# A change to a kernel

A Trainium2 kernel in raw Bass for eight cores. Each change is traced through the code before it is run; then its result is given, and at the end why.

## The reference

~~~python
import numpy as np
import jax
import jax.numpy as jnp
def _softmax(x, axis=-1):
    return jax.nn.softmax(x, axis=axis)
def _gelu(x):
    return jax.nn.gelu(x, approximate=True)
def _silu(x):
    return jax.nn.silu(x)
def _sigmoid(x):
    return jax.nn.sigmoid(x)
def _layernorm(x, axis=-1, eps=1e-05):
    m = jnp.mean(x, axis=axis, keepdims=True)
    v = jnp.var(x, axis=axis, keepdims=True)
    return (x - m) / jnp.sqrt(v + eps)
def _scatter_add(tgt, idx, src, axis=0):
    return tgt.at[idx].add(src)
def _segment_sum(src, seg, n):
    return jax.ops.segment_sum(src, seg, n)
kernel_name = 'mk_flamingo_gated_d1_seqx_r2_74310a'
def setup_inputs(seed: int=0):
    np.random.seed(seed)
    _w = jnp.asarray
    def _rec_inputs():
        import jax
        import jax.numpy as jnp
        _rk = jax.random.key(seed)
        x = -0.0005207 + 1.001 * jax.random.normal(jax.random.fold_in(_rk, 1), (16, 512, 512), jnp.float32)
        _lenS = 512 - jax.random.randint(jax.random.fold_in(_rk, 7), (16,), 0, max(1, 512 // 4) + 1, jnp.int32)
        _lenS2 = 512 - jax.random.randint(jax.random.fold_in(_rk, 8), (16,), 0, max(1, 512 // 4) + 1, jnp.int32)
        _ctx_1024P = jax.random.normal(jax.random.fold_in(_rk, 11), (16, 16, 512), jnp.float32)
        _ctx_1024c = jax.random.dirichlet(jax.random.fold_in(_rk, 511), 0.3 * jnp.ones((16,), jnp.float32), (16, 512))
        _ctx_1024t = jnp.einsum('bsk,bkd->bsd', _ctx_1024c, _ctx_1024P)
        _ctx_1024t = _ctx_1024t * jax.lax.rsqrt(jnp.mean(jnp.square(_ctx_1024t)) + 1e-12) * 0.953939
        ctx_1024 = -0.000514642 + 1.00011 * (_ctx_1024t + 0.3 * jax.random.normal(jax.random.fold_in(_rk, 611), (16, 512, 512), jnp.float32))
        _g = jax.random.normal(jax.random.fold_in(_rk, 9001), (2, 1), jnp.float32)
        _g = jnp.sign(_g) * jnp.maximum(jnp.abs(_g), 1.0) + (_g == 0) * 1.0
        g_xattn = _g[0]
        g_ffn = _g[1]
        return (x, ctx_1024, g_xattn, g_ffn)
    x, ctx_1024, g_xattn, g_ffn = _rec_inputs()
    def _L0_xattn_setup():
        import jax, jax.numpy as jnp
        import numpy as np
        HEADS = 16
        LOCAL_ATTN_CTX = 128
        NEG = -1000000000.0
        def _split_heads(x, h):
            B, N, D = x.shape
            return x.reshape(B, N, h, D // h).transpose(0, 2, 1, 3)
        def _local_mask(n, ctx):
            idx = jnp.arange(n)
            return (jnp.abs(idx[:, None] - idx[None, :]) <= ctx).astype(jnp.float32)
        key = jax.random.key(seed)
        kq, kk, kv = jax.random.split(key, 3)
        B, N, D = (1, 1024, 512)
        q = jax.random.normal(kq, (B, N, D), dtype=jnp.float32)
        k = jax.random.normal(kk, (B, N, D), dtype=jnp.float32)
        v = jax.random.normal(kv, (B, N, D), dtype=jnp.float32)
        return {'q': q, 'k': k, 'v': v}
    _L0_xattn_all = _L0_xattn_setup()
    _L0_xattn_in = {k: v for k, v in _L0_xattn_all.items() if k in ()}
    del _L0_xattn_all
    def _L0_ffn_setup():
        import jax, jax.numpy as jnp
        import numpy as np
        EXP_W, MAN_W = (4, 3)
        EXP_MAC, MAN_MAC = (5, 10)
        B, S, D = (8, 1024, 512)
        H = 4 * D
        def float_quantize(x, exp, man):
            bias = 2 ** (exp - 1) - 1
            min_exp = 1 - bias
            max_val = (2.0 - 2.0 ** (-man)) * 2.0 ** bias
            ax = jnp.abs(x)
            e = jnp.floor(jnp.log2(jnp.where(ax > 0, ax, 1.0)))
            e = jnp.maximum(e, float(min_exp))
            scale = jnp.exp2(e - man)
            q = jnp.round(x / scale) * scale
            q = jnp.where(jnp.abs(q) > max_val, jnp.sign(x) * jnp.inf, q)
            return jnp.where(ax == 0, x, q)
        key = jax.random.key(seed)
        k = jax.random.split(key, 5)
        return {'x': jax.random.normal(k[0], (B, S, D), dtype=jnp.float32), 'w1': jax.random.normal(k[1], (H, D), dtype=jnp.float32) * 0.02, 'b1': jax.random.normal(k[2], (H,), dtype=jnp.float32) * 0.02, 'w2': jax.random.normal(k[3], (D, H), dtype=jnp.float32) * 0.02, 'b2': jax.random.normal(k[4], (D,), dtype=jnp.float32) * 0.02}
    _L0_ffn_all = _L0_ffn_setup()
    _L0_ffn_in = {k: v for k, v in _L0_ffn_all.items() if k in ('w1', 'b1', 'w2', 'b2')}
    del _L0_ffn_all
    return {'x': x, 'ctx_1024': ctx_1024, 'g_xattn': g_xattn, 'g_ffn': g_ffn, 'L0_ffn_w1': _L0_ffn_in['w1'], 'L0_ffn_b1': _L0_ffn_in['b1'], 'L0_ffn_w2': _L0_ffn_in['w2'], 'L0_ffn_b2': _L0_ffn_in['b2']}
def reference(x, ctx_1024, g_xattn, g_ffn, L0_ffn_w1, L0_ffn_b1, L0_ffn_w2, L0_ffn_b2):
    import jax
    import jax.numpy as jnp
    def _L0_xattn_ref(q, k, v):
        import jax, jax.numpy as jnp
        import numpy as np
        HEADS = 16
        LOCAL_ATTN_CTX = 128
        NEG = -1000000000.0
        def _split_heads(x, h):
            B, N, D = x.shape
            return x.reshape(B, N, h, D // h).transpose(0, 2, 1, 3)
        def _local_mask(n, ctx):
            idx = jnp.arange(n)
            return (jnp.abs(idx[:, None] - idx[None, :]) <= ctx).astype(jnp.float32)
        B, N, D = q.shape
        qh = _split_heads(q, HEADS)
        kh = _split_heads(k, HEADS)
        vh = _split_heads(v, HEADS)
        dh = D // HEADS
        scale = 1.0 / np.sqrt(dh).astype(np.float32)
        mask = _local_mask(N, LOCAL_ATTN_CTX)
        w = jnp.einsum('bhnd,bhmd->bhnm', qh, kh) * scale
        w = w * mask + NEG * (1.0 - mask)
        w = jax.nn.softmax(w, axis=-1)
        a = jnp.einsum('bhnm,bhmd->bhnd', w, vh)
        return a.transpose(0, 2, 1, 3).reshape(B, N, D)
    def _L0_ffn_ref(x, w1, b1, w2, b2):
        import jax, jax.numpy as jnp
        import numpy as np
        EXP_W, MAN_W = (4, 3)
        EXP_MAC, MAN_MAC = (5, 10)
        B, S, D = (8, 1024, 512)
        H = 4 * D
        def float_quantize(x, exp, man):
            bias = 2 ** (exp - 1) - 1
            min_exp = 1 - bias
            max_val = (2.0 - 2.0 ** (-man)) * 2.0 ** bias
            ax = jnp.abs(x)
            e = jnp.floor(jnp.log2(jnp.where(ax > 0, ax, 1.0)))
            e = jnp.maximum(e, float(min_exp))
            scale = jnp.exp2(e - man)
            q = jnp.round(x / scale) * scale
            q = jnp.where(jnp.abs(q) > max_val, jnp.sign(x) * jnp.inf, q)
            return jnp.where(ax == 0, x, q)
        h = jax.nn.relu(jnp.einsum('bsd,hd->bsh', x, w1) + b1)
        hq = float_quantize(h, EXP_W, MAN_W)
        wq = float_quantize(w2, EXP_W, MAN_W)
        bq = float_quantize(b2, EXP_MAC, MAN_MAC)
        out = jnp.einsum('bsh,dh->bsd', hq, wq) + bq
        out = float_quantize(out, EXP_MAC, MAN_MAC)
        return out
    x = x + jnp.tanh(g_xattn[0]) * _L0_xattn_ref(_layernorm(x, axis=-1), ctx_1024, ctx_1024)
    x = x + jnp.tanh(g_ffn[0]) * _L0_ffn_ref(_layernorm(x, axis=-1), L0_ffn_w1, L0_ffn_b1, L0_ffn_w2, L0_ffn_b2)
    return x
_drawn_inputs = setup_inputs
def setup_inputs(seed=0):
    import zlib
    import numpy as np
    out = dict(_drawn_inputs(seed))
    spreads = {}
    factors = {'L0_ffn_b1': 4.816, 'L0_ffn_b2': 3.718}
    for name, (base, spread) in spreads.items():
        noise = np.random.default_rng([zlib.crc32(name.encode()), seed]).standard_normal(out[name].shape)
        drawn = base * np.exp(spread * noise) if base else spread * noise
        out[name] = jnp.asarray(drawn.astype(out[name].dtype))
    for name, factor in factors.items():
        out[name] = (out[name] * factor).astype(out[name].dtype)
    return out
~~~

## The kernel

This version passes the check below. Parts that the changes do not touch are left out, as marked.

~~~python
from contextlib import ExitStack
import numpy as np
import concourse.bass as bass
from concourse import mybir
ALU = mybir.AluOpType
ACT = mybir.ActivationFunctionType
F32 = mybir.dt.float32
BF16 = mybir.dt.bfloat16
F16 = mybir.dt.float16
F8 = mybir.dt.float8e4
CORES = 8
P = 128
HEADS = 16
LOCAL = 128
NEG = -1e9
EPS = 1e-5
BLK = 4
DC = 4
GRP = 4
GROUPS = HEADS // GRP
PAIRS = HEADS // 2
HALF = 2
BIG = 3.0e38
ROWS = 3 * (512 // HEADS)
QUERIES = 3
K_DIRECT, Q_DIRECT = 2, 1
PROBS = 3
PE_SUMS = 12
W1_STAGES = 4
W2_PIECES = 16
EXP_LAG = 2
NMAX_LAG = GRP
NMAXT_LAG = GRP + 2
ST_LAG = 8
EXPT_LAG = ST_LAG + 1
SELECT_LAG = EXPT_LAG + GRP - 1
PV_LAG = ST_LAG + 8
ONES_LAG = PV_LAG + 1
PICK_AT = HEADS - GRP + ONES_LAG + 2
SPARE = 3 * P
MAXIMA = slice(512 - P // 2, 512)
LAST_PV = HEADS - GRP + PV_LAG
OUT_COPY_AT = LAST_PV + 1
OUT_AT = LAST_PV + 3
ATTN_AT = OUT_AT
X1_AT = ATTN_AT + 1
STATS2_AT = X1_AT + 1
NORM2_AT = STATS2_AT + 2
XT_AT = NORM2_AT + 1
QT_AT = -20
STATS1_AT, NORM1_AT, Q_HI_AT, Q_LO_AT = QT_AT - 7, QT_AT - 5, QT_AT - 4, QT_AT - 2
KT_AT = -24
K_HI_AT, K_LO_AT = KT_AT - 6, KT_AT - 5
Q_LATER = {1: 11, 2: 8}
FFN_AT = HEADS * (HALF - 1) + XT_AT + 2
FFN1_RATE, FFN2_RATE = 8, 4
WARM_UP = 24
FILLED = range(4, 40)
W1_AT, W1_STEP = 8, 4
W2_AT, W2_STEP = FFN_AT - 4, 2
BULK_AT, BULK_STEP = 16, 8
def window(qb):
    lo, hi = max(0, qb - 1), min(BLK - 1, qb + 1)
    return lo, hi - lo + 1, (lo - qb + 1) * P
def key_due(t, at, blocks):
    return [n for n in range(K_DIRECT, blocks) if t == at + HEADS * n]
def query_due(t, at, blocks):
    return [n for n in range(Q_DIRECT, blocks) if t == at + HEADS * n + Q_LATER.get(n, 0)]
def head(t, lag, blocks):
    s = t - lag
    return [(s // HEADS, s % HEADS, s)] if 0 <= s < HEADS * blocks else []
def unit(t, lag, blocks):
    return [(n, h // GRP, s // GRP) for n, h, s in head(t, lag, blocks) if h % GRP == 0]
def flamingo_block(nc, x, ctx_in, g_xattn, g_ffn, w1t, b1t, w2t, b2, picks, out):
    NB, N, D = x.shape
    FT = w1t.shape[0]
    F = FT * P
    DH = D // HEADS
    SCALE = float(DH) ** -0.5
    BLOCKS = NB * BLK
    HALVES = BLOCKS // HALF
    FFN1_SLOTS = FT * 3 * DC // FFN1_RATE
    FFN2_SLOTS = FT // FFN2_RATE
    FFN_SLOTS = FFN1_SLOTS + HALF * FFN2_SLOTS
    assert N == BLK * P and D == DC * P and F == FT * P and FFN_SLOTS == HALF * HEADS
    def due(t, at):
        return [n for n in range(BLOCKS) if t == HEADS * n + at]
    def ffn1_done_at(s, f):
        return FFN_AT + FFN_SLOTS * s + (3 * DC * (f + 1) - 1) // FFN1_RATE
    def ffn2_done_at(n):
        return FFN_AT + FFN_SLOTS * (n // HALF) + FFN1_SLOTS + FFN2_SLOTS * (n % HALF + 1) - 1
    def sums_on_pe(u):
        return u < PE_SUMS
    def ones_due(t):
        return [u for n, g, u in unit(t, ONES_LAG, BLOCKS) if sums_on_pe(u)]
    def picks_due(t):
        return [n for n in range(BLOCKS) if t == HEADS * n + PICK_AT and sums_on_pe(GROUPS * n)]
    def maxima_due(t, beside_transposed):
        return [(n, g, u) for n, g, u in unit(t, NMAXT_LAG, BLOCKS) if sums_on_pe(u) == beside_transposed]
    T_TILES = [t for t in range(FFN_AT + FFN_SLOTS * HALVES)
               if head(t, ST_LAG, BLOCKS) or ones_due(t) or maxima_due(t, True)]
    S_TILES = [t for t in range(FFN_AT + FFN_SLOTS * HALVES)
               if head(t, 0, BLOCKS) or picks_due(t) or maxima_due(t, False)]
    CLOCK = range(0, FFN_AT + FFN_SLOTS * HALVES + 4)
    with ExitStack() as stack:
        def sb(name, shape, dt):
            return stack.enter_context(nc.sbuf_tensor(name, shape, dt))
        def bank(name):
            return stack.enter_context(nc.psum_tensor(name, [P, 512], F32))
        def sem(name):
            return stack.enter_context(nc.semaphore(name))
        ctx_sb = [sb(f"ctx_sb{b}", [P, BLK, D], F32) for b in range(NB)]
        x1 = [sb(f"x1_{b}", [P, BLK, D], F32) for b in range(NB)]
        norm1 = sb("norm1", [P, D], F32)
        norm2 = sb("norm2", [P, 2, D], F32)
        q_split = sb("q_split", [P, 2, HEADS, 2, DH], F16)
        k_split = sb("k_split", [P, 2, HEADS, 2, DH], F16)
        queries = sb("queries", [P, QUERIES, HEADS, P], F16)
        keys = sb("keys", [P, BLK, HEADS, P], F16)
        packed_k = sb("packed_k", [P, PAIRS, P], F16)
        packed_q = sb("packed_q", [P, PAIRS, P], F16)
        w1_hi = sb("w1_hi", [P, DC, F], F16)
        w1_lo = sb("w1_lo", [P, DC, F], BF16)
        w2_q = sb("w2_q", [P, FT, D], F8)
        xt_hi = sb("xt_hi", [P, DC, 2, HALF, P], F16)
        xt_lo = sb("xt_lo", [P, DC, 2, HALF, P], F16)
        hq = sb("hq", [P, FT, 2, HALF * P], F8)
        masked = sb("masked", [P, 3, 3 * P], F32)
        probs_t = sb("probs_t", [P, PROBS, GRP, 3 * P], F32)
        nmax = sb("nmax", [P, 2, P], F16)
        out_t = sb("out_t", [P, GROUPS * P], F32)
        sums_t = sb("sums_t", [P, GROUPS * P], F32)
        attn = sb("attn", [P, D], F32)
        y16 = sb("y16", [P, HALF, D], F16)
        y = sb("y", [P, HALF, D], F32)
        mask = sb("mask", [P, 3 * P], F32)
        ident = sb("ident", [P, P], F32)
        ident16 = sb("ident16", [P, P], F16)
        ones = sb("ones", [P, DH], F32)
        b1_sb = sb("b1_sb", [P, FT], F32)
        b2_q = sb("b2_q", [P, D], F16)
        gates = sb("gates", [P, 2], F32)
        tg = sb("tg", [P, 2], F32)
        nbias = sb("nbias", [P, BLOCKS * HEADS], F32)
        sums = sb("sums", [P, BLOCKS, HEADS], F32)
        rsum = sb("rsum", [P, HEADS], F32)
        stats1 = sb("stats1", [P, BLOCKS, 6], F32)
        aggr1 = sb("aggr1", [P, BLOCKS, 2], F32)
        veps1 = sb("veps1", [P, BLOCKS], F32)
        rstd1 = sb("rstd1", [P, BLOCKS], F32)
        stats2 = sb("stats2", [P, BLOCKS, 6], F32)
        aggr2 = sb("aggr2", [P, BLOCKS, 2], F32)
        veps2 = sb("veps2", [P, BLOCKS], F32)
        rstd2 = sb("rstd2", [P, BLOCKS], F32)
        mhalf = sb("mhalf", [P, 1], F32)
        s_bank = [bank(f"s_bank{i}") for i in range(2)]
        t_bank = [bank(f"t_bank{i}") for i in range(2)]
        f_bank = [bank(f"f_bank{i}") for i in range(2)]
        o_bank = bank("o_bank")
        m_bank = bank("m_bank")
        consts_ready, small_in = sem("consts_ready"), sem("small_in")
        ones_ready, nmax_ready = sem("ones_ready"), sem("nmax_ready")
        picks_landed = [sem(f"picks_landed{i}") for i in range(BLK)]
        gates_ready, b2_ready = sem("gates_ready"), sem("b2_ready")
        x_landed = [sem(f"x_landed{n}") for n in range(BLOCKS)]
        ctx_landed = [sem(f"ctx_landed{n}") for n in range(BLOCKS)]
        w1_landed = [sem(f"w1_landed{i}") for i in range(W1_STAGES)]
        w2_landed = [sem(f"w2_landed{i}") for i in range(2)]
        w1_hi_done, w1_lo_done, w2_done = sem("w1_hi_done"), sem("w1_lo_done"), sem("w2_done")
        stored = [sem(f"stored{i}") for i in range(HALF)]
        stats1_done, aggr1_done, veps1_done = sem("stats1_done"), sem("aggr1_done"), sem("veps1_done")
        rstd1_done, norm1_done = sem("rstd1_done"), sem("norm1_done")
        q_hi_done, q_lo_done = sem("q_hi_done"), sem("q_lo_done")
        k_hi_done, k_lo_done = sem("k_hi_done"), sem("k_lo_done")
        qT_done, q_even, q_odd = sem("qT_done"), sem("q_even"), sem("q_odd")
        kT_done, k_even, k_odd = sem("kT_done"), sem("k_even"), sem("k_odd")
        k_lo_first, kT_first, k_rows_first = sem("k_lo_first"), sem("kT_first"), sem("k_rows_first")
        q_hi_first, q_lo_first, qT_first = sem("q_hi_first"), sem("q_lo_first"), sem("qT_first")
        q_rows_first = sem("q_rows_first")
        k_even_first, k_odd_first = sem("k_even_first"), sem("k_odd_first")
        q_even_first, q_odd_first = sem("q_even_first"), sem("q_odd_first")
        q_packed, k_packed = sem("q_packed"), sem("k_packed")
        q_rows = [sem(f"q_rows{i}") for i in range(QUERIES)]
        k_rows = [sem(f"k_rows{i}") for i in range(BLK)]
        scores_done, max_done, exp_done = sem("scores_done"), sem("max_done"), sem("exp_done")
        nmax_hi_done, nmax_done, sums_done = sem("nmax_hi_done"), sem("nmax_done"), sem("sums_done")
        nmaxT_done, nmax_rows = sem("nmaxT_done"), sem("nmax_rows")
        st_done, expt_done, sel_done, pv_done = sem("st_done"), sem("expt_done"), sem("sel_done"), sem("pv_done")
        sums_copied, sums_picked, rsum_done = sem("sums_copied"), sem("sums_picked"), sem("rsum_done")
        out_copied, outT_done, attn_done, x1_done = sem("out_copied"), sem("outT_done"), sem("attn_done"), sem("x1_done")
        stats2_done, aggr2_done, veps2_done = sem("stats2_done"), sem("aggr2_done"), sem("veps2_done")
        rstd2_done, norm2_done = sem("rstd2_done"), sem("norm2_done")
        xT_done, xt_hi_done, xt_lo_done = sem("xT_done"), sem("xt_hi_done"), sem("xt_lo_done")
        ffn1_done, hq_done, ffn2_done = sem("ffn1_done"), sem("hq_done"), sem("ffn2_done")
        y16_done, y_done = sem("y16_done"), sem("y_done")
        x_rows = x.rearrange("b (t p) d -> (b t) p d", p=P)
        out_rows = out.rearrange("b (t p) d -> (b t) p d", p=P)
        ctx_rows = ctx_in.rearrange("b (t p) d -> (b t) p d", p=P)
        def x1_of(n):
            return x1[n // BLK][:, n % BLK, :]
        def ctx_of(n):
            return ctx_sb[n // BLK][:, n % BLK, :]
        def by_head(rows):
            return rows.rearrange("p (h d) -> p h d", h=HEADS)
        def place(h):
            return h % 2 * PAIRS + h // 2
        def group_of(block, g):
            return block.rearrange("p (o e) t -> p o e t", o=2)[:, :, g * GRP // 2:(g + 1) * GRP // 2, :]
        def nmax_broadcast(tile):
            rows = tile[ROWS:P, MAXIMA].bitcast(F16)
            return rows.unsqueeze(1).unsqueeze(1).broadcast_to([P - ROWS, 2, GRP // 2, P])
        def k_rows_of(n):
            return 16 * sum(1 if i < K_DIRECT else 4 for i in range(n % BLK, n + 1, BLK))
        def q_rows_of(n):
            return 16 * sum(1 if i < Q_DIRECT else 4 for i in range(n % QUERIES, n + 1, QUERIES))
        def xt_of(xt, n):
            return xt[:, :, n // HALF % 2, n % HALF, :]
        selects = []
        for u in range(BLOCKS * GROUPS):
            qb = u // GROUPS % BLK
            selects += [(u, 0, True)] if qb > 0 else []
            selects += [(u, (window(qb)[1] - 1) * P, False)] if qb < BLK - 1 else []
        def last_select(u):
            return sum(1 for v, _, _ in selects if v <= u)
        def width_of(u):
            return window(u // GROUPS % BLK)[1]
        def w1_tile(f):
            return slice(None), slice(None), slice(f * P, (f + 1) * P)
        def w1_stage(f):
            i = f % W1_STAGES
            quarter = FT // 4
            buffer = (hq[:, (i + 1) * quarter:(i + 2) * quarter].rearrange("p f s t -> p (f s t)") if i < 3
                      else y16[:].rearrange("p t d -> p (t d)"))
            return buffer.bitcast(F32).rearrange("p (c o) -> p c o", c=DC)
        def w2_stage(k):
            return y[:, k % 2, :]
        jobs = []
        for n in range(BLOCKS):
            jobs.append((HEADS * n + OUT_AT, 1, "out", n))
            jobs.append((HEADS * n + XT_AT, 1, "xT", n))
        for t in CLOCK:
            jobs += [(t, 3, "kT", n) for n in key_due(t, KT_AT, BLOCKS)]
            jobs += [(t, 2, "qT", n) for n in query_due(t, QT_AT, BLOCKS)]
        jobs.sort()
        def split_rows(bank):
            return bank[:].bitcast(F16).rearrange("p (h t) -> p h t", h=PAIRS)
        FIRST, SECOND = slice(0, PAIRS // 2), slice(PAIRS // 2, PAIRS)
        def heads_of(pairs):
            return slice(2 * pairs.start, 2 * pairs.stop)
        def early_bank(kind, n, pairs):
            banks = {("qT", 0): (m_bank, f_bank[1]), ("kT", 0): (o_bank, t_bank[0]), ("kT", 1): (f_bank[0], t_bank[1])}
            return banks[kind, n][0 if pairs == FIRST else 1]
        def even_rows(kind, n, pairs):
            return split_rows(early_bank(kind, n, pairs))[0:2 * DH, pairs]
        def odd_rows(kind, n, pairs):
            return split_rows(early_bank(kind, n, pairs))[2 * DH:4 * DH, pairs]
        def both(block, pairs):
            return block.rearrange("p (o e) t -> p o e t", o=2)[:, :, pairs, :]
        block = stack.enter_context(nc.Block())
        @block.sync
        def _(sp):
            sp.dma_start(x1_of(0), x_rows[0]).then_inc(x_landed[0], 16)
            sp.dma_start(ctx_of(0), ctx_rows[0]).then_inc(ctx_landed[0], 16)
            for n in range(1, BLK):
                sp.dma_start(ctx_of(n), ctx_rows[n]).then_inc(ctx_landed[n], 16)
                if n == 1:
                    sp.wait_ge(ctx_landed[n], 16)
                sp.dma_start(x1_of(n), x_rows[n]).then_inc(x_landed[n], 16)
                if n == 1:
                    for kb in range(2):
                        sp.dma_start(keys[ROWS:P, kb, :, :], picks).then_inc(picks_landed[kb], 16)
                elif n == 2:
                    for kb in range(2, BLK):
                        sp.dma_start(keys[ROWS:P, kb, :, :], picks).then_inc(picks_landed[kb], 16)
            for i, gate in enumerate((g_xattn, g_ffn)):
                sp.dma_start(gates[:, i:i + 1], gate.rearrange("(a n) -> a n", a=1).broadcast_to([P, 1])).then_inc(small_in, 16)
            sp.dma_start(b1_sb[:], b1t).then_inc(small_in, 16)
            sp.dma_start(norm2[:, 1, :], b2.rearrange("(a n) -> a n", a=1).broadcast_to([P, D])).then_inc(small_in, 16)
            for t in CLOCK:
                for n in key_due(t, KT_AT + 2, BLOCKS):
                    if n >= K_DIRECT:
                        sp.wait_ge(k_packed, n - K_DIRECT + 1)
                        if n >= BLK:
                            sp.wait_ge(st_done, HEADS * (n - 2))
                        for odd in range(2):
                            to = keys[:, n % BLK, odd * PAIRS:(odd + 1) * PAIRS, :]
# ... lines 287 to 299 left out
                for n in range(BLK, BLOCKS):
                    if t == BULK_AT + BULK_STEP * (n - BLK):
                        sp.dma_start(ctx_of(n), ctx_rows[n]).then_inc(ctx_landed[n], 16)
                    if t == BULK_AT + BULK_STEP * (n - BLK) + BULK_STEP // 2:
                        sp.dma_start(x1_of(n), x_rows[n]).then_inc(x_landed[n], 16)
                for f in range(FT):
                    if t == max(0, W1_AT + W1_STEP * (f - W1_STAGES) + 2):
                        if f >= W1_STAGES:
                            sp.wait_ge(w1_lo_done, 2 * (f - W1_STAGES + 1))
                        sp.dma_start(w1_stage(f), w1t[f]).then_inc(w1_landed[f % W1_STAGES], 16)
                for k in range(W2_PIECES):
                    if t == W2_AT + W2_STEP * (k - 2) + 1:
# ... lines 312 to 321 left out
        def _(pool):
# ... lines 323 to 337 left out
            def k_lo(n):
                pool.wait_ge(k_hi_done, n + 1)
                for pairs, done in ((FIRST, k_lo_first), (SECOND, k_lo_done)):
                    hs = heads_of(pairs)
                    nc.gpsimd.tensor_tensor(k_split[:, n, hs, 0, :], by_head(ctx_of(n))[:, hs], k_split[:, n, hs, 1, :],
                                            ALU.subtract).then_inc(done, 1)
# ... lines 344 to 347 left out
            for t in CLOCK:
                for n in key_due(t, K_LO_AT, BLOCKS):
                    pool.wait_ge(k_hi_done, n + 1)
                    nc.gpsimd.tensor_tensor(k_split[:, n % 2, :, 0, :], by_head(ctx_of(n)), k_split[:, n % 2, :, 1, :],
                                            ALU.subtract).then_inc(k_lo_done, 1)
                for n, g, u in unit(t, SELECT_LAG, BLOCKS):
                    pool.wait_ge(expt_done, GRP * (u + 1))
                    for v, col, before in selects:
                        if v == u:
                            corner = probs_t[:, u % PROBS, :, col:col + P]
                            nc.gpsimd.affine_select(out=corner, in_=corner, compare_op=ALU.is_ge, fill=0.0, base=0,
                                                    pattern=[[0, GRP], [-1 if before else 1, P]],
                                                    channel_multiplier=1 if before else -1).then_inc(sel_done, 1)
                for n in due(t, STATS2_AT + 1):
                    pool.wait_ge(veps2_done, n + 1)
# ... lines 363 to 370 left out
                for k in range(W2_PIECES):
                    if t == W2_AT + W2_STEP * k:
                        pool.wait_ge(w2_landed[k % 2], 16 * (k // 2 + 1))
                        nc.gpsimd.tensor_copy(w2_q[:, k, :], w2_stage(k), saturate=False).then_inc(w2_done, 1)
                for f in range(FT):
                    for part in range(2):
                        if t == W1_AT + W1_STEP * f + 1 + part:
                            pool.wait_ge(w1_hi_done, f + 1)
                            rows = slice(part * DC // 2, (part + 1) * DC // 2)
                            nc.gpsimd.tensor_tensor(w1_lo[w1_tile(f)][:, rows], w1_stage(f)[:, rows],
                                                    w1_hi[w1_tile(f)][:, rows], ALU.subtract
                                                    ).then_inc(w1_lo_done, 1)
        @block.scalar
        def _(act):
            def k_hi(n):
                act.wait_ge(ctx_landed[n], 16)
                if n >= 2:
                    act.wait_ge(kT_done, n - 1)
                nc.scalar.activation(k_split[:, n % 2, :, 1, :], by_head(ctx_of(n)), ACT.Copy).then_inc(k_hi_done, 1)
            def q_odd_copy(pairs, ready, done):
                act.wait_ge(ready, 1)
                nc.scalar.activation(queries[0:2 * DH, 0, PAIRS:HEADS, :][:, pairs], odd_rows("qT", 0, pairs),
                                     ACT.Copy).then_inc(done, 1)
            def k_odd_copy(n, pairs, ready, done):
                act.wait_ge(ready, n + 1)
                nc.scalar.activation(keys[0:2 * DH, n, PAIRS:HEADS, :][:, pairs], odd_rows("kT", n, pairs),
                                     ACT.Copy).then_inc(done, 1)
            k_hi(0)
            act.wait_ge(norm1_done, 1)
            for pairs, done in ((FIRST, q_hi_first), (SECOND, q_hi_done)):
                hs = heads_of(pairs)
                nc.scalar.activation(q_split[:, 0, hs, 0, :], by_head(norm1[:])[:, hs], ACT.Copy).then_inc(done, 1)
            k_hi(1)
            q_odd_copy(FIRST, qT_first, q_odd_first)
            k_odd_copy(0, FIRST, kT_first, k_odd_first)
            k_odd_copy(1, FIRST, kT_first, k_odd_first)
            q_odd_copy(SECOND, qT_done, q_odd)
            k_odd_copy(0, SECOND, kT_done, k_odd)
            k_odd_copy(1, SECOND, kT_done, k_odd)
            k_hi(2)
            act.wait_ge(q_even, 1)
            act.wait_ge(q_odd, 1)
            nc.scalar.activation(both(queries[2 * DH:3 * DH, 0], SECOND), both(queries[0:DH, 0], SECOND),
                                 ACT.Copy).then_inc(q_rows[0], 16)
            for n in range(K_DIRECT):
                act.wait_ge(k_even, n + 1)
                act.wait_ge(k_odd, n + 1)
                nc.scalar.activation(both(keys[2 * DH:3 * DH, n], SECOND), both(keys[DH:2 * DH, n], SECOND),
                                     ACT.Copy).then_inc(k_rows[n], 16)
            for t in CLOCK:
                for s in range(HALVES):
                    for f in range(FT):
                        if t == ffn1_done_at(s, f) + 1:
                            act.wait_ge(ffn1_done, s * FT + f + 1)
                            if s == 0 and f in (FT // 4, FT // 2, 3 * FT // 4):
                                act.wait_ge(w1_lo_done, 2 * (FT - W1_STAGES + 4 * f // FT))
                            nc.scalar.activation(hq[:, f, s % 2, :], f_bank[(f + 1) % 2][:, 0:HALF * P], ACT.Relu,
                                                 bias=b1_sb[:, f:f + 1], saturate=False).then_inc(hq_done, 1)
                if t == 12:
                    act.wait_ge(small_in, 64)
                    nc.scalar.activation(tg[:], gates[:], ACT.Tanh).then_inc(gates_ready, 1)
                if t - 1 in T_TILES:
                    tile = t_bank[T_TILES.index(t - 1) % 2]
                    for u in ones_due(t - 1):
                        act.wait_ge(sums_done, u + 1)
                        for n, h, m in head(t - 1, ST_LAG, BLOCKS):
                            act.wait_ge(st_done, m + 1)
                        if u % GROUPS == 0 and u > 0:
                            act.wait_ge(sums_picked, u // GROUPS)
                        nc.scalar.activation(sums_t[:, u % GROUPS * P:(u % GROUPS + 1) * P], tile[:, SPARE:SPARE + P],
                                             ACT.Copy).then_inc(sums_copied, 1)
                    for n, h, m in head(t - 1, ST_LAG, BLOCKS):
                        u, width = m // GRP, window(n % BLK)[1]
                        act.wait_ge(st_done, m + 1)
                        if h % GRP == 0 and u >= PROBS:
                            act.wait_ge(pv_done, u - PROBS + 1)
                            if sums_on_pe(u - PROBS):
                                act.wait_ge(sums_done, u - PROBS + 1)
                        nc.scalar.activation(probs_t[:, u % PROBS, h % GRP, 0:width * P], tile[:, 0:width * P],
                                             ACT.Exp, scale=SCALE).then_inc(expt_done, 1)
                    for n, g, u in maxima_due(t - 1, True):
                        act.wait_ge(nmaxT_done, u + 1)
                        nc.scalar.activation(group_of(queries[ROWS:P, n % QUERIES], g), nmax_broadcast(tile),
                                             ACT.Copy).then_inc(nmax_rows, 1)
                for n, h, m in head(t, EXP_LAG, BLOCKS):
                    if not sums_on_pe(m // GRP):
                        act.wait_ge(max_done, m + 1)
                        scaled = masked[:, m % 3, 0:window(n % BLK)[1] * P]
                        nc.scalar.activation(scaled, scaled, ACT.Exp, bias=nbias[:, m:m + 1], scale=-1.0,
                                             accum_out=sums[:, n, h:h + 1]).then_inc(exp_done, 1)
                for f in range(FT):
                    if t == W1_AT + W1_STEP * f:
                        act.wait_ge(w1_landed[f % W1_STAGES], 16 * (f // W1_STAGES + 1))
                        nc.scalar.activation(w1_hi[w1_tile(f)], w1_stage(f), ACT.Copy).then_inc(w1_hi_done, 1)
                for n in due(t, XT_AT):
                    act.wait_ge(xT_done, n + 1)
                    if n >= 2 * HALF:
                        act.wait_ge(ffn1_done, FT * (n // HALF - 1))
                    nc.scalar.activation(xt_of(xt_hi, n), m_bank[:].rearrange("p (c t) -> p c t", c=DC),
                                         ACT.Copy).then_inc(xt_hi_done, 1)
                for n in query_due(t, Q_HI_AT, BLOCKS):
                    act.wait_ge(norm1_done, n + 1)
                    if n >= 2:
                        act.wait_ge(qT_done, n - 1)
                    nc.scalar.activation(q_split[:, n % 2, :, 0, :], by_head(norm1[:]), ACT.Copy).then_inc(q_hi_done, 1)
                for n in key_due(t, K_HI_AT, BLOCKS):
                    if n > 2:
                        k_hi(n)
        @block.vector
        def _(dve):
            def q_even_copy(pairs, ready, done):
                dve.wait_ge(ready, 1)
                nc.vector.tensor_copy(queries[0:2 * DH, 0, 0:PAIRS, :][:, pairs], even_rows("qT", 0, pairs)).then_inc(done, 1)
            def k_even_copy(n, pairs, ready, done):
                dve.wait_ge(ready, n + 1)
                nc.vector.tensor_copy(keys[0:2 * DH, n, 0:PAIRS, :][:, pairs], even_rows("kT", n, pairs)).then_inc(done, 1)
            def q_third_rows(pairs, even, odd, done, by):
                dve.wait_ge(even, 1)
                dve.wait_ge(odd, 1)
                nc.vector.tensor_copy(both(queries[2 * DH:3 * DH, 0], pairs), both(queries[0:DH, 0], pairs)).then_inc(done, by)
            def k_third_rows(n, pairs, even, odd, done, by):
                dve.wait_ge(even, n + 1)
                dve.wait_ge(odd, n + 1)
                nc.vector.tensor_copy(both(keys[2 * DH:3 * DH, n], pairs), both(keys[DH:2 * DH, n], pairs)).then_inc(done, by)
# ... lines 495 to 516 left out
            for t in CLOCK:
# ... lines 518 to 552 left out
                for n in range(BLOCKS):
                    if t == ffn2_done_at(n) + 1:
                        dve.wait_ge(ffn2_done, n + 1)
                        dve.wait_ge(b2_ready, 1)
                        if n >= HALF:
                            dve.wait_ge(y_done, n - HALF + 1)
                        nc.vector.tensor_tensor(y16[:, n % HALF, :], f_bank[(n + 1) % HALF][:], b2_q[:], ALU.add).then_inc(y16_done, 1)
                for n in due(t, XT_AT):
                    dve.wait_ge(xt_hi_done, n + 1)
                    nc.vector.tensor_tensor(xt_of(xt_lo, n), m_bank[:].rearrange("p (c t) -> p c t", c=DC),
                                            xt_of(xt_hi, n), ALU.subtract).then_inc(xt_lo_done, 1)
                for n, g, u in unit(t, NMAX_LAG, BLOCKS):
                    if not sums_on_pe(u):
                        dve.wait_ge(max_done, GRP * (u + 1))
                        dve.wait_ge(nmaxT_done, u - 1)
                        nc.vector.tensor_scalar(nmax[:, u % 2, ROWS:ROWS + GRP], nbias[:, GRP * u:GRP * (u + 1)], 1 / SCALE, None,
                                                ALU.mult).then_inc(nmax_hi_done, 1)
                if t in S_TILES:
                    tile = s_bank[S_TILES.index(t) % 2]
                    for n, h, m in head(t, 0, BLOCKS):
                        _, width, col = window(n % BLK)
                        u = m // GRP
                        dve.wait_ge(scores_done, m + 1)
                        if sums_on_pe(u):
                            if m == 0:
                                dve.wait_ge(nmax_ready, 1)
                            if h % GRP == 0 and u >= 2:
                                dve.wait_ge(nmaxT_done, u - 1)
                            scale, least = -1.0, nmax[:, u % 2, ROWS + h % GRP:ROWS + h % GRP + 1]
                        else:
                            if not sums_on_pe((m - 3) // GRP):
                                dve.wait_ge(exp_done, m - 3 - PE_SUMS * GRP + 1)
                            scale, least = -SCALE, nbias[:, m:m + 1]
# ... lines 586 to 598 left out
                for n in due(t, ATTN_AT):
                    if not sums_on_pe(GROUPS * n):
                        dve.wait_ge(attn_done, n)
                        dve.wait_ge(exp_done, HEADS * (n + 1) - GRP * PE_SUMS)
# ... lines 603 to 615 left out
                for n in range(BLOCKS):
                    if t == ffn2_done_at(n) + 2:
                        dve.wait_ge(y16_done, n + 1)
                        if n >= HALF:
                            dve.wait_ge(stored[n % HALF], 16 * (n // HALF))
                        nc.vector.scalar_tensor_tensor(out=y[:, n % HALF, :], in0=y16[:, n % HALF, :], scalar=tg[:, 1:2],
                                                       in1=x1_of(n), op0=ALU.mult, op1=ALU.add).then_inc(y_done, 1)
                for n in query_due(t, STATS1_AT, BLOCKS):
# ... lines 624 to 630 left out
                for n in query_due(t, NORM1_AT, BLOCKS):
                    dve.wait_ge(rstd1_done, n + 1)
                    dve.wait_ge(q_lo_done, n)
                    nc.vector.tensor_scalar(norm1[:], x1_of(n), aggr1[:, n, 0:1],
                                            rstd1[:, n:n + 1], ALU.subtract, ALU.mult).then_inc(norm1_done, 1)
                for n, g, u in unit(t, NMAX_LAG, BLOCKS):
                    if not sums_on_pe(u):
                        dve.wait_ge(nmax_hi_done, u - PE_SUMS + 1)
                        nc.vector.scalar_tensor_tensor(out=nmax[:, u % 2, ROWS + GRP:ROWS + 2 * GRP], in0=nbias[:, GRP * u:GRP * (u + 1)],
# ... lines 640 to 642 left out
        def _(pe):
            pe.wait_ge(consts_ready, 6)
            def wait_m_bank(i):
                if i == 0:
                    pe.wait_ge(q_even_first, 1)
                    pe.wait_ge(q_odd_first, 1)
                else:
                    _, _, kind, n = jobs[i - 1]
                    if kind == "kT":
# ... lines 652 to 654 left out
                    elif kind == "out":
                        pe.wait_ge(attn_done, n + 1)
                    else:
                        pe.wait_ge(xt_lo_done, n + 1)
            def wait_t_bank(k):
                if k < 2:
                    pe.wait_ge(k_even, k + 1)
                    pe.wait_ge(k_odd, k + 1)
                else:
                    for _, _, m in head(T_TILES[k - 2], ST_LAG, BLOCKS):
                        pe.wait_ge(expt_done, m + 1)
                    for u in ones_due(T_TILES[k - 2]):
                        pe.wait_ge(sums_copied, u + 1)
                    for _, _, u in maxima_due(T_TILES[k - 2], True):
                        pe.wait_ge(nmax_rows, u + 1)
            def transpose_maxima(tile, u):
                nc.tensor.transpose(tile[:, MAXIMA].bitcast(F16), nmax[:, u % 2, :], ident16[:]).then_inc(nmaxT_done, 1)
            def transpose_pairs(to, split, pairs=slice(0, PAIRS)):
                for pair in range(pairs.start, pairs.stop):
                    last = nc.tensor.transpose(split_rows(to)[:, pair],
                                               split[:, 2 * pair:2 * pair + 2].rearrange("p h a d -> p (h a d)"), ident16[:])
                return last
            def m_bank_jobs(t, place):
                for i, (at, when, kind, n) in enumerate(jobs):
# ... lines 679 to 684 left out
                    elif kind == "qT":
                        pe.wait_ge(q_lo_done, n + 1)
                        transpose_pairs(m_bank, q_split[:, n % 2]).then_inc(qT_done, 1)
                    else:
                        if kind == "out":
                            pe.wait_ge(out_copied, n + 1)
                        else:
                            pe.wait_ge(norm2_done, n + 1)
                        src = out_t[:] if kind == "out" else norm2[:, n % 2, :]
                        for c in range(DC):
                            last = nc.tensor.transpose(m_bank[:, c * P:(c + 1) * P], src[:, c * P:(c + 1) * P], ident[:])
                        last.then_inc(outT_done if kind == "out" else xT_done, 1)
            def ffn(t, part):
                s, n = divmod(t - FFN_AT, FFN_SLOTS)
                if not 0 <= s < HALVES:
                    return
                if n < FFN1_SLOTS:
                    for k in range(part * FFN1_RATE // 2, (part + 1) * FFN1_RATE // 2):
                        f, i = divmod(n * FFN1_RATE + k, 3 * DC)
                        if i == 0:
                            if f == 0:
                                pe.wait_ge(xt_lo_done, HALF * (s + 1))
                            if s == 0:
                                pe.wait_ge(w1_lo_done, 2 * (f + 1))
                            if f >= 2:
                                pe.wait_ge(hq_done, s * FT + f - 1)
                            elif s > 0:
                                pe.wait_ge(y16_done, HALF * (s - 1) + f + 1)
                        w, xt = ((w1_hi, xt_hi), (w1_hi, xt_lo), (w1_lo, xt_hi))[i // DC]
                        last = nc.tensor.matmul(f_bank[(f + 1) % 2][:, 0:HALF * P], w[:, i % DC, f * P:(f + 1) * P],
                                                xt[:, i % DC, s % 2].rearrange("p t c -> p (t c)"),
                                                start=(i == 0), stop=(i == 3 * DC - 1))
                        if i == 3 * DC - 1:
                            last.then_inc(ffn1_done, 1)
                else:
                    tb, n = divmod(n - FFN1_SLOTS, FFN2_SLOTS)
                    for k in range(part * FFN2_RATE // 2, (part + 1) * FFN2_RATE // 2):
                        f = n * FFN2_RATE + k
                        if f == 0 and tb == 0:
                            pe.wait_ge(hq_done, s * FT + FT - 1)
                        if s == 0 and tb == 0:
                            pe.wait_ge(w2_done, f + 1)
                        if f == FT - FFN2_RATE and tb == 0:
                            pe.wait_ge(hq_done, (s + 1) * FT)
                        last = nc.tensor.matmul(f_bank[(tb + 1) % 2][:], hq[:, f, s % 2, tb * P:(tb + 1) * P], w2_q[:, f, :],
                                                start=(f == 0), stop=(f == FT - 1))
                    if f == FT - 1:
                        last.then_inc(ffn2_done, 1)
            for _ in range(WARM_UP):
# ... lines 734 to 743 left out
            for t in CLOCK:
# ... lines 745 to 754 left out
                for n, h, m in head(t, ST_LAG, BLOCKS):
                    lo, width, _ = window(n % BLK)
                    if h == 0 and n < BLK:
                        for kb in range(0 if n == 0 else n + 1, lo + width):
                            pe.wait_ge(picks_landed[kb], 16)
                    if h % GRP == 0:
# ... lines 761 to 790 left out
                for n, h, m in head(t, 0, BLOCKS):
                    b, qb = divmod(n, BLK)
                    lo, width, _ = window(qb)
                    if m == 0:
                        pe.wait_ge(q_rows_first, 1)
                        pe.wait_ge(k_rows_first, K_DIRECT)
                    if h == (HEADS // 2 if n == 0 else 0):
                        pe.wait_ge(q_rows[n % QUERIES], q_rows_of(n))
                        for kb in range(0 if qb == 0 else qb + 1, lo + width):
                            pe.wait_ge(k_rows[kb], k_rows_of(b * BLK + kb))
                    nc.tensor.matmul(tile[:, 0:width * P], queries[0:ROWS, n % QUERIES, place(h), :],
# ... lines 802 to 809 left out
                m_bank_jobs(t, 3)
                for n, g, u in unit(t, PV_LAG, BLOCKS):
                    lo, width, _ = window(n % BLK)
                    own = n % BLK - lo
                    pe.wait_ge(expt_done, GRP * (u + 1))
                    if g == 0 and n > 0:
                        pe.wait_ge(out_copied, n)
                    for step, j in enumerate([own, *(i for i in range(width) if i != own)]):
# ... lines 818 to 837 left out
def kernel(**inputs):
# ... lines 839 to 843 left out
    hidden, width = w1.shape
    arrays["L0_ffn_w1"] = np.ascontiguousarray(w1.reshape(hidden // P, P, DC, P).transpose(0, 3, 2, 1))
    arrays["L0_ffn_b1"] = np.ascontiguousarray(b1.reshape(hidden // P, P).T)
    arrays["L0_ffn_w2"] = np.ascontiguousarray(
# ... lines 848 to 857 left out
    for name, a in arrays.items():
        shape = (per_core,) + a.shape[1:] if name in own else a.shape
        args.append(nc.dram_tensor(f"in_{name}", shape, mybir.dt.from_np(a.dtype), kind="ExternalInput").ap())
    args.append(nc.dram_tensor("out_y", (per_core,) + arrays["x"].shape[1:], F32, kind="ExternalOutput").ap())
    flamingo_block(nc, *args)
    maps = []
    for c in range(CORES):
        rows = slice(c * per_core, (c + 1) * per_core)
        maps.append({f"in_{name}": np.ascontiguousarray(a[rows]) if name in own else a for name, a in arrays.items()})
    r = run_bass_kernel_spmd(nc, maps, core_ids=list(range(CORES)))
    return np.concatenate([r.results[c]["out_y"] for c in range(CORES)], axis=0)
~~~

## The check

Each version is built for the chip and then run in the instruction-level simulator with its race detector on. The run must end, and the outputs must be finite and agree with the reference within bounds. A version can fail by a data race, a semaphore race, a deadlock, NaN or inf, wrong values, a read of memory that it has not written, or a refusal by the build. The simulator fills memory that was never written with NaN and refuses most reads of bytes that still belong to an earlier tile.

## Change 1, to the kernel above

~~~diff
--- before.py
+++ after.py
@@ -56,7 +56,7 @@
 FFN1_RATE, FFN2_RATE = 8, 4
 WARM_UP = 24
 FILLED = range(4, 40)
-W1_AT, W1_STEP = 8, 4
+W1_AT, W1_STEP = 12, 4
 W2_AT, W2_STEP = FFN_AT - 4, 2
 BULK_AT, BULK_STEP = 16, 8
 def window(qb):
@@ -96,7 +96,8 @@
     def picks_due(t):
         return [n for n in range(BLOCKS) if t == HEADS * n + PICK_AT and sums_on_pe(GROUPS * n)]
     def maxima_due(t, beside_transposed):
-        return [(n, g, u) for n, g, u in unit(t, NMAXT_LAG, BLOCKS) if sums_on_pe(u) == beside_transposed]
+        return [(n, g, u) for n, g, u in unit(t, NMAXT_LAG - (1 if beside_transposed else 0), BLOCKS)
+                if sums_on_pe(u) == beside_transposed]
     T_TILES = [t for t in range(FFN_AT + FFN_SLOTS * HALVES)
                if head(t, ST_LAG, BLOCKS) or ones_due(t) or maxima_due(t, True)]
     S_TILES = [t for t in range(FFN_AT + FFN_SLOTS * HALVES)
@@ -121,6 +122,7 @@
         packed_q = sb("packed_q", [P, PAIRS, P], F16)
         w1_hi = sb("w1_hi", [P, DC, F], F16)
         w1_lo = sb("w1_lo", [P, DC, F], BF16)
+        w1_raw = sb("w1_raw", [P, W1_STAGES, DC * P], F32)
         w2_q = sb("w2_q", [P, FT, D], F8)
         xt_hi = sb("xt_hi", [P, DC, 2, HALF, P], F16)
         xt_lo = sb("xt_lo", [P, DC, 2, HALF, P], F16)
@@ -227,11 +229,7 @@
         def w1_tile(f):
             return slice(None), slice(None), slice(f * P, (f + 1) * P)
         def w1_stage(f):
-            i = f % W1_STAGES
-            quarter = FT // 4
-            buffer = (hq[:, (i + 1) * quarter:(i + 2) * quarter].rearrange("p f s t -> p (f s t)") if i < 3
-                      else y16[:].rearrange("p t d -> p (t d)"))
-            return buffer.bitcast(F32).rearrange("p (c o) -> p c o", c=DC)
+            return w1_raw[:, f % W1_STAGES].rearrange("p (c o) -> p c o", c=DC)
         def w2_stage(k):
             return y[:, k % 2, :]
         jobs = []
@@ -422,8 +420,6 @@
                     for f in range(FT):
                         if t == ffn1_done_at(s, f) + 1:
                             act.wait_ge(ffn1_done, s * FT + f + 1)
-                            if s == 0 and f in (FT // 4, FT // 2, 3 * FT // 4):
-                                act.wait_ge(w1_lo_done, 2 * (FT - W1_STAGES + 4 * f // FT))
                             nc.scalar.activation(hq[:, f, s % 2, :], f_bank[(f + 1) % 2][:, 0:HALF * P], ACT.Relu,
                                                  bias=b1_sb[:, f:f + 1], saturate=False).then_inc(hq_done, 1)
                 if t == 12:
~~~

### Trace

1. The diff, hunk by hunk.
 - `W1_AT` goes from 8 to 12. It moves the sync loads of `w1t[f]`, the Act `w1_hi` copies and the Pool `w1_lo` subtracts.
 - `maxima_due(t, True)` uses lag `NMAXT_LAG - 1`, and the `False` form keeps `NMAXT_LAG`. It touches `T_TILES`, `t_bank`, `nmaxT_done`, `nmax_rows` and the `queries[ROWS:P]` rows.
 - A new SBUF tensor `w1_raw` is [128, 4, 512] F32.
 - `w1_stage(f)` returns a slot of `w1_raw` in place of quarters of `hq` and `y16`.
 - In the Act ReLU, the wait on `w1_lo_done` at f = 4, 8, 12 is removed.

2. Clock constants. ST_LAG = 8, NMAXT_LAG = 6, PV_LAG = 16, ONES_LAG = 17. LAST_PV = 12 + 16 = 28, OUT_AT = 31, X1_AT = 32, STATS2_AT = 33, NORM2_AT = 35, XT_AT = 36, FFN_AT = 16 + 36 + 2 = 54. FT = 16 and BLOCKS = 8.

3. Space. `w1_raw` adds 4 * 512 * 4 = 8192 bytes per partition. The large tensors are: ctx and x1 32768, norms 6144, splits 8192, queries 12288, keys 16384, packed 4096, w1 32768, w2 8192, xt 8192, hq 8192, masked 4608, probs_t 18432, out_t, sums_t and attn 6144, y16 and y 6144. That is 172544. With `w1_raw` it is 180736, and the small tensors add about 6 KB, for roughly 186.5 KB. The Trainium skill's page on SBUF gives about 208 KiB usable (212992 bytes), so the tensor fits.

4. Does the staging still hold its order? `sp.dma_start(w1_stage(f), ...)` runs at t = max(0, 4f - 2): f=0 at 0, f=1 at 2, f=4 at 14, f=15 at 58. For f=4 the wait is `w1_lo_done >= 2`, both Pool parts of tile 0, which themselves wait `w1_hi_done >= 1`. So both readers of slot 0 have finished. For f=15 the wait is 24, tile 11, whose second part is at Pool clock 12 + 44 + 2 = 58. Each slot has its own `w1_landed` semaphore, and the next load of that slot comes only after the earlier value was consumed. The view is [P, 4, 128] F32, the same shape as before. This closes.

5. Can the later W1 clock starve the FFN into a cycle? Act copies tile 15 at t = 72 and Pool ends it at 74. PE asks for `w1_lo_done >= 32` at 54 + 180 // 8 = 76. Tile 8 ends at 46 and is asked for at 66. At Pool clock 58, W2 piece 4 needs a sync load from clock 55, ahead of the W1 load at 58 on the sync queue. Every producer stands at an earlier or equal clock, so no cycle appears in the printed lines.

6. The removed wait. `act.wait_ge(w1_lo_done, ...)` kept ReLU from overwriting quarters of `hq` that Pool still read as staging. The printed lines no longer stage anything in `hq` or `y16`. PE still waits `w1_lo_done` itself before tile f. The removal closes with `w1_raw`.

7. The maxima, first trips. `unit(t, 5)` gives t = 4u + 5: u=0 at 5, u=1 at 9, u=3 at 17, u=11 at 49. Before, it was 4u + 6. Are the maxima ready? The last head of u is scored at clock 4u + 3, and DVE handles it at clock 4u + 3 in the `if t in S_TILES` block, so the producer is still two clocks earlier. Act writes `queries[ROWS:P]` at 4u + 6, ahead of the ST head at 4u + 8. `T_TILES` becomes 5, 8, 9, ... in place of 6, 8, 9, ..., so indices 0, 1, 2 keep their banks. `wait_t_bank`, PE and Act use the same list. Timing closes.

8. Does the moved transpose share its bank with something new? `transpose_maxima` writes `tile[:, MAXIMA]`, MAXIMA = slice(448, 512), on all partitions. The sums are read by Act as `tile[:, SPARE:SPARE + P]`, columns 384 to 511, for `ones_due(t - 1)`. `ones_due` is `unit(t, ONES_LAG)`, t = 4u + 17: 17, 21, 25, ... which is 1 modulo 4.
 Before, maxima fell at 2 modulo 4 and never met it. Now both are 1 modulo 4. At t = 17, sums u=0 and maxima u=3 fall in one tile. `T_TILES.index(17)` = 10, so it is `t_bank[0]`. Columns 448 to 511 belong to both. It repeats at 21, 25, ..., 49: nine collisions, with maxima u=3 to 11 on sums u=0 to 8.

9. Does a wait separate the two uses? The only guard on a tile is `wait_t_bank(k)`, which looks at `T_TILES[k - 2]`. Nothing printed lets Act drain one use before PE makes the other in the same tile. Act's order at clock 18 is: wait `sums_done >= 1`, wait `st_done >= 10`, copy the sums, exp of head 9, wait `nmaxT_done >= 4`, copy the maxima. Whichever PE write comes second destroys the other.

10. Which PE order applies? The PE lines for ones and for the call of `transpose_maxima` are left out. The exp reads the same bank after waiting only on `st_done`. At the old maxima clocks no sums wait came before it, so in the passing code the maxima transpose had to precede ST on PE. The Trainium skill on TensorE has matmuls start and complete in program order. So Act's sums copy, which waits `st_done >= 10`, comes after the transpose, and that pair is no race. The order of ones against maxima stays unseen.

11. Case A, ones first and transpose second. Columns 448 to 511 then hold transposed `nmax`. Its values sit in columns from ROWS = 96 upward, so partitions 0 to 95 receive the filler columns, which are presumably zero (their fill is not printed). Act copies that into `sums_t[:, 0:128]` as the sums of queries 64 to 127 for three heads of the group. A zero sum gives an infinite reciprocal in `rsum`, and inf reaches `attn` and the output.

12. Case B, transpose first and ones second. `nmax_broadcast(tile)` then reads partitions 96 to 127 of columns 448 to 511 as F16, but these are halves of F32 sums. The low halves are essentially arbitrary bits, and about one in 32 has all five exponent bits set. With 64 low halves in each of nine collisions, about 18 non-finite values enter `queries[ROWS:P]`. The ST product with the `picks` rows of `keys` turns them into NaN, zeros in picks included, and exp carries them on. The other values are finite but wrong maxima.

13. Remaining places. `maxima_due(t, False)` keeps clock 4u + 6 for u >= 12, and `S_TILES` does not change. Maxima u=0 to 2 at 5, 9, 13 meet no sums, so block 0's first three groups get correct maxima.

14. Weighing. The staging change, the space and the moved clocks close. The overlap of MAXIMA with SPARE in one tile is certain on every schedule, since both uses are fixed by t. Either PE order leads to non-finite values: infinite reciprocals in case A, NaN from reinterpreted halves in case B. Finite wrong values would be the result if the filler is nonzero. A race would come only if the hidden PE order puts one write beyond both waits. The forecast is a failure by NaN or inf, with wrong values as the nearest alternative.

Verdict before the run: it produces NaN or inf (chance of passing: 3 in 100).

### Result

The version produced NaN or inf.

~~~text
NonfiniteError: rsum has 24576 nonfinite elements, 37.5%
~~~

## Trying a fix

Steps 8 and 11 of the trace found this fault. The 37.5% in `rsum` fits case A: three quarters of the heads times queries 64 to 127, half of the queries. A repair can give `MAXIMA` a tile without `SPARE`. Clocks 4u + 4 do that and keep the maxima early.

~~~diff
--- before.py
+++ after.py
@@ -97,5 +97,5 @@
         return [n for n in range(BLOCKS) if t == HEADS * n + PICK_AT and sums_on_pe(GROUPS * n)]
     def maxima_due(t, beside_transposed):
-        return [(n, g, u) for n, g, u in unit(t, NMAXT_LAG - (1 if beside_transposed else 0), BLOCKS)
+        return [(n, g, u) for n, g, u in unit(t, NMAXT_LAG - (2 if beside_transposed else 0), BLOCKS)
                 if sums_on_pe(u) == beside_transposed]
     T_TILES = [t for t in range(FFN_AT + FFN_SLOTS * HALVES)
~~~

Maxima now fall at 0 modulo 4 and sums at 1, so no tile holds both. DVE ends a group's maxima at clock 4u + 3, one clock ahead of the transpose, and `T_TILES` starts 4, 8, 9, so later tiles keep their banks. The last early transpose is at 48, before the first unshifted one at 54. Space is unchanged. The risk is a left-out line that orders DVE's clock after PE's next one, or a fault in `w1_raw` that was hidden. Chance of passing: 87 in 100.

The patched version passed the check.

The residues show that maxima at 4u + 4 share no tile with sums, and the pass shows that no left-out wait blocks the earlier clock; the patched version was not run on a chip. The patch cures the fault and adds no wait. It keeps the maxima early, two clocks ahead of the original lag where the change took one, which leaves DVE one clock of lead. `w1_raw` and the later W1 clock passed together with it.

## Why change 1 failed

The rule comes from the code: two results placed in one `tile` need disjoint columns or disjoint partitions, unless the first is read before the second is written. Before the change only the clocks kept `SPARE:SPARE + P` and `MAXIMA` apart: maxima fell at 2 modulo 4 and sums at 1.

A chip is harmed too (not run): the Trainium skill's PSUM page says a 2-byte transpose overwrites and never accumulates, whatever was there.

The trace in hindsight. Step 8 decided it, by finding the residues equal and the columns overlapping, and step 11 gave the mechanism. Step 12 is false in its count "64 low halves in each of nine collisions": 64 is per partition, and partitions 96 to 127 hold 32 * 64 = 2048, though the rows may repeat the same values. The result speaks to the doubt left in step 10: the nonfinite share of `rsum` fits case A, ones first and transpose second, and supports the zero filler that step 11 presumed. Steps 10 and 11 rested on left-out PE lines and on the unprinted fill of `nmax`. The staging, space and W1 clock findings of steps 3 to 6 agree with the patched version, which keeps those edits.

To carry over. When a lag changes in a clocked schedule, recompute which uses fall on the same tick and compare the columns they take in the shared PSUM tile; a wait on the tile's previous use does not separate two uses of the same tick.
